# A change to a kernel

A Trainium2 kernel in raw Bass. Each change is traced through the code before it is run; then its result is given, and at the end why.

## The inputs

The reference program's inputs, by name, type and shape:

~~~text
x: float32 [64, 64, 256]
cond_256: float32 [64, 64]
L0_cond_norm_w: float32 [256, 64]
L0_cond_up_w: float32 [2048, 256]
L0_cond_down_w: float32 [256, 1024]
L1_cond_attn_gamma_w: float32 [256, 64]
L1_cond_attn_beta_w: float32 [256, 64]
L1_cond_W_q: float32 [256, 256]
L1_cond_W_k: float32 [256, 256]
L1_cond_W_v: float32 [256, 256]
L1_cond_W_o: float32 [256, 256]
L1_cond_attn_alpha_w: float32 [256, 64]
L1_cond_ffn_gamma_w: float32 [256, 64]
L1_cond_ffn_beta_w: float32 [256, 64]
L1_cond_gate_w: float32 [1024, 256]
L1_cond_hidden_w: float32 [1024, 256]
L1_cond_out_w: float32 [256, 1024]
L1_cond_out_b: float32 [256]
L1_cond_ffn_alpha_w: float32 [256, 64]
L2_cond_Wd: float32 [128, 256]
L2_cond_bd: float32 [128]
L2_cond_Wu: float32 [256, 128]
L2_cond_bu: float32 [256]
L2_cond_Wdd: float32 [32768, 64]
L2_cond_bdd: float32 [32768]
L2_cond_Wdu: float32 [32768, 64]
L2_cond_bdu: float32 [32768]
L3_cond_weight: float32 [256]
L3_cond_bias: float32 [256]
L3_cond_lin_w: float32 [256, 64]
L3_cond_lin_b: float32 [256]
~~~

## The kernel

This version passes the check below. Parts that the changes do not touch are left out, as marked.

~~~python
from contextlib import ExitStack
import numpy as np
import concourse.bass as bass
from concourse import mybir
F32 = mybir.dt.float32
F32R = mybir.dt.float32r
BF16 = mybir.dt.bfloat16
ALU = mybir.AluOpType
ACT = mybir.ActivationFunctionType
AX = mybir.AxisListType
P = 128
B, L, D = 64, 64, 256
TOKENS = B * L
HALVES = D // P
CB = 8
T = CB * L
CHUNKS = TOKENS // T
FF = 1024
# ... lines 19 to 24 stand in the diff
ROUND = 1.5 * 2.0 ** 23
SCALE0, GAMMA_A, BETA_A, ALPHA_A, GAMMA_F, BETA_F, ALPHA_F, SHIFT3 = range(8)
def span(c, n):
    return slice(c * n, (c + 1) * n) if isinstance(c, int) else bass.ds(c * n, n)
def over_tokens(vec):
    shape = list(vec.shape)
# ... lines 31 to 37 stand in the diff
            return stack.enter_context(nc.sbuf_tensor(name, shape, dt))
        def sem(name):
            return ctx.enter_context(nc.semaphore(name))
        bank = [ctx.enter_context(nc.psum_tensor(f"bank{i}", [P, 512], F32)) for i in range(4)]
        score = ctx.enter_context(nc.psum_tensor("score", [P, 4, 512], F32))
        bank += [score[:, i, :] for i in range(4)]
        scratch = nc.dram_tensor("generated", [P, GSTAGES, GCOLS], F32, kind="Internal").ap()
        x = sb(ctx, "x", [P, HALVES, TOKENS])
        cv = sb(ctx, "cv", [P, 8, HALVES, B])
        vec = sb(ctx, "vec", [P, 6, HALVES])
        w2 = sb(ctx, "w2", [P, HALVES])
        ones = sb(ctx, "ones", [P, P])
        mean1 = sb(ctx, "mean1", [P, P])
        ident = sb(ctx, "ident", [P, P])
        eps6 = sb(ctx, "eps6", [P, 2])
        eps5 = sb(ctx, "eps5", [P, 2])
        parity = sb(ctx, "parity", [P, 2])
        raw_a = sb(ctx, "raw_a", [P, 2 * 2048])
        raw_b = sb(ctx, "raw_b", [P, 2048])
        wscale = sb(ctx, "wscale", [P, 4])
        LIN_B, WEIGHT, BIAS, BU, OUT_B, BD = range(6)
        base3 = nc.dram_tensor("base3", [2, 3, GSTAGES * GCOLS], BF16, kind="Internal").ap()
        hsd = sb(ctx, "hsd", [P, P])
        pick = sb(ctx, "pick", [6, P], BF16)
        gb = sb(ctx, "gb", [6, 2, GCOLS], BF16)
        gin = raw_a[:, 2 * GCOLS:4 * GCOLS].rearrange("p (s n) -> p s n", s=2)
        gout = raw_b[:].rearrange("p (s n) -> p s n", s=2)
        raw_ready = sem("raw_ready")
        down_in = sem("down_in")
        x_in = [sem("x_in0"), sem("x_in1"), sem("x_in_rest")]
        base_sent = sem("base_sent")
        gout_sent = [sem("gout_sent0"), sem("gout_sent1")]
        def setup():
            w = ExitStack()
            with w:
                cT = sb(w, "cT", [P, B])
                cW = sb(w, "cW", [COND, 8, D])
                cin = sb(w, "cin", [P, 2, 512])
                cs = sb(w, "cs", [P, 512])
                c3 = sb(w, "c3", [P, 3, 512], BF16)
                pickf = sb(w, "pickf", [6, P])
                small_in = sem("small_in")
                base_in = sem("base_in")
                set_pool = sem("set_pool")
                set_dve = sem("set_dve")
                hs_ready = sem("hs_ready")
                cv_psum = sem("cv_psum")
                cv_dve = sem("cv_dve")
                tanh_ready = sem("tanh_ready")
                c_ready = sem("c_ready")
                xTh = xT.rearrange("(h p) n -> p h n", p=P)
                with nc.Block() as block:
                    @block.sync
                    def _(sp):
                        for dst, src in ((cT[0:COND], condT), (cT[COND:P], condT), (cW[:], condW), (vec[:], vecs), (parity[:], mask)):
# ... lines 93 to 99 stand in the diff
                            sp.dma_start(x[:, :, span(c, T)], xTh[:, :, span(c, T)]).then_inc(x_in[2], 16)
                        sp.wait_ge(c_ready, 6)
                        for h in range(2):
                            sp.dma_start(base3[h].rearrange("i (s n) -> s i n", n=512), c3[h * 64:(h + 1) * 64]).then_inc(base_sent, 16)
                        sp.wait_ge(base_sent, 32)
                    @block.gpsimd
                    def _(pool):
                        nc.gpsimd.memset(ident[:], 0.0).then_inc(set_pool, 1)
                        nc.gpsimd.memset(pickf[:], 1.0).then_inc(set_pool, 1)
                        pool.wait_ge(set_pool, 2)
                        nc.gpsimd.affine_select(out=ident[:], in_=ident[:], compare_op=ALU.not_equal, fill=1.0,
                                                base=0, pattern=[[-1, P]], channel_multiplier=1).then_inc(set_pool, 1)
                        nc.gpsimd.affine_select(out=pickf[:, 0:B], in_=pickf[:, 0:B], compare_op=ALU.is_ge, fill=0.0,
                                                base=2, pattern=[[0, B]], channel_multiplier=-1).then_inc(set_pool, 1)
                        nc.gpsimd.affine_select(out=pickf[:, B:P], in_=pickf[:, B:P], compare_op=ALU.is_ge, fill=0.0,
                                                base=-3, pattern=[[0, B]], channel_multiplier=1).then_inc(set_pool, 1)
                        norm0.pool_sum(pool, 0, True)
                        norm0.pool_newton(pool, 0, True)
                        pool.wait_ge(cv_dve, 3)
                        norm0.pool_gamma(pool, 0)
                        norm0.pool_sum(pool, 1)
                    @block.vector
                    def _(dve):
                        nc.vector.memset(hsd[:], 0.0).then_inc(hs_ready, 1)
                        nc.vector.memset(ones[:], 1.0).then_inc(set_dve, 1)
                        nc.vector.memset(mean1[:], 1.0 / D).then_inc(set_dve, 1)
                        for tile, eps in ((eps6, 1e-6), (eps5, 1e-5)):
                            nc.vector.memset(tile[:, 0:1], eps).then_inc(set_dve, 1)
                            nc.vector.memset(tile[:, 1:2], eps / 2).then_inc(set_dve, 1)
                        dve.wait_ge(small_in, 80)
                        dve.wait_ge(hs_ready, 1)
                        for h in range(2):
                            at = slice(h * COND, (h + 1) * COND)
                            nc.vector.tensor_scalar(hsd[at, at], cT[at], 0.1, None, ALU.mult).then_inc(hs_ready, 1)
                        dve.wait_ge(cv_psum, 1)
                        nc.vector.tensor_scalar(cv[:, 0].rearrange("p h b -> p (h b)"), bank[4][:, 0:128], 1.0, None,
                                                ALU.add).then_inc(cv_dve, 1)
                        nc.vector.tensor_copy(cv[:, 1:4].rearrange("p v h b -> p (v h b)"), bank[4][:, 128:512]).then_inc(cv_dve, 1)
                        nc.vector.tensor_copy(cv[:, 4:7].rearrange("p v h b -> p (v h b)"), bank[5][:, 0:384]).then_inc(cv_dve, 1)
                        dve.wait_ge(tanh_ready, 2)
                        nc.vector.tensor_tensor(w2[:], vec[:, WEIGHT, :], vec[:, WEIGHT, :], ALU.mult).then_inc(cv_dve, 1)
                        for h in range(HALVES):
                            nc.vector.tensor_scalar(cv[:, SHIFT3, h], cv[:, SHIFT3, h], vec[:, BIAS, h:h + 1],
                                                    vec[:, WEIGHT, h:h + 1], ALU.add, ALU.mult).then_inc(cv_dve, 1)
                        dve.wait_ge(cv_dve, 6)
                        for h in range(HALVES):
                            nc.vector.tensor_scalar(cv[:, SHIFT3, h], cv[:, SHIFT3, h], vec[:, BIAS, h:h + 1], None,
                                                    ALU.add).then_inc(cv_dve, 1)
                        dve.wait_ge(set_pool, 5)
                        nc.vector.tensor_copy(pick[:], pickf[:]).then_inc(hs_ready, 1)
                        def split(n):
                            split_weights(None, dve, raw_a[:], up_hi, up_lo, by_tile[n:n + 4], uph_ready, upl_ready, n)
# ... lines 152 to 158 stand in the diff
                            dve.wait_ge(c_ready, 2 * i + 1)
                            nc.vector.tensor_copy(c3[:, i], cs[:]).then_inc(c_ready, 1)
                            if i < 2:
                                dve.wait_ge(c_ready, 2 * i + 2)
                                nc.vector.tensor_tensor(cs[:], cs[:], c3[:, i], ALU.subtract).then_inc(c_ready, 1)
                        norm0.dve_lo(dve, 0, 0)
                    @block.scalar
                    def _(act):
                        act.wait_ge(small_in, 80)
                        act.wait_ge(cv_psum, 1)
                        act.wait_ge(cv_dve, 3)
                        for h in range(HALVES):
                            nc.scalar.activation(cv[:, SHIFT3, h], bank[5][:, 384 + h * B:384 + (h + 1) * B], ACT.Tanh,
                                                 bias=vec[:, LIN_B, h:h + 1]).then_inc(tanh_ready, 1)
                        act.wait_ge(x_in[0], 16)
                        norm0.act_square(act, 0, True)
                        norm0.act_read(act, 0, True)
                        norm0.act_root(act, 0)
                        act.wait_ge(raw_ready, 16)
                        split_weights(act, None, raw_a[:], up_hi, up_lo, by_tile, uph_ready, upl_ready)
                        act.wait_ge(x_in[1], 16)
                        norm0.act_square(act, 1)
                        norm0.act_hi(act, 0, 0)
                        norm0.act_read(act, 1)
                        norm0.act_root(act, 1)
                    @block.tensor
                    def _(pe):
                        pe.wait_ge(small_in, 80)
                        for v in range(8):
                            for h in range(HALVES):
                                at = (v % 4) * 128 + h * 64
                                mm = nc.tensor.matmul(bank[4 + v // 4][:, at:at + B], cW[:, v, h * P:(h + 1) * P], cT[0:COND],
                                                      start=True, stop=True)
                        mm.then_inc(cv_psum, 1)
                        pe.wait_ge(cv_dve, 3)
                        pe.wait_ge(tanh_ready, 2)
                        norm0.pe_mean(pe, 0, True)
                        norm0.pe_mean(pe, 1)
        class InverseRoot:
            def __init__(self, s, name, eps, ms, ms_ready, used, shared=None):
                self.eps, self.ms, self.ms_ready, self.used = eps, ms, ms_ready, used
                self.base = 0
                if shared is not None:
                    self.mse, self.y0, self.y15, self.nt, self.rinv = shared.mse, shared.y0, shared.y15, shared.nt, shared.rinv
                    self.y0_ready, self.newton = shared.y0_ready, shared.newton
                    return
                self.mse = sb(s, name + "_mse", [P, T])
                self.y0 = sb(s, name + "_y0", [P, T])
                self.y15 = sb(s, name + "_y15", [P, T])
                self.nt = sb(s, name + "_nt", [P, T])
# ... lines 209 to 211 left out
            def read(self, c):
                return (self.base + c) * 3 + 1
            def act_read(self, act, c, first=False):
                at = self.base + c
# ... lines 216 to 218 left out
                nc.scalar.activation(self.mse[:], self.ms, ACT.Identity, bias=self.eps[:, 1:2], scale=0.5).then_inc(self.y0_ready, 1)
            def act_root(self, act, c):
                at = self.base + c
# ... lines 222 to 225 left out
            def pool_newton(self, pool, c, first=False):
                at = self.base + c
# ... lines 228 to 236 left out
        class Norm(InverseRoot):
            def __init__(self, s, name, gamma, beta, ms_bank, shared=None, base=0, n_base=0):
# ... lines 239 to 242 left out
                self.base, self.n_base = base, n_base
# ... lines 244 to 258 left out
            def next_layer(self, gamma, beta, ms_bank):
                return Norm(ctx, "norm", gamma, beta, ms_bank, self, self.base + CHUNKS, self.normed(CHUNKS - 1))
            def by_bank(self, ms_bank):
                return Norm(ctx, "norm", self.gamma, self.beta, ms_bank, self, self.base, self.n_base)
            def act_square(self, act, c, first=False):
                if not first:
                    act.wait_ge(self.sqs_ready, self.base + c)
                nc.scalar.activation(self.sq[:], x[:, :, span(c, T)], ACT.Square).then_inc(self.sq_ready, 1)
            def pool_sum(self, pool, c, first=False):
                pool.wait_ge(self.sq_ready, self.base + c + 1)
                if not first:
                    pool.wait_ge(self.ms_ready, self.base + c)
                nc.gpsimd.tensor_tensor(self.sqs[:], self.sq[:, 0], self.sq[:, 1], ALU.add).then_inc(self.sqs_ready, 1)
            def pe_mean(self, pe, c, first=False):
                pe.wait_ge(self.sqs_ready, self.base + c + 1)
# ... lines 274 to 276 left out
            def dve_scale(self, dve, c, first=False):
                dve.wait_ge(self.newton, (self.base + c) * 4 + 4)
                if not first:
                    dve.wait_ge(self.hi_ready, self.base + c)
                    dve.wait_ge(self.lo_ready, self.base + c)
                nc.vector.tensor_tensor(self.n[:], x[:, :, span(c, T)], over_second(self.rinv[:], HALVES),
                                        ALU.mult).then_inc(self.xr_ready, 1)
            def pool_gamma(self, pool, c):
                pool.wait_ge(self.xr_ready, self.base + c + 1)
                n4 = self.n[:].rearrange("p h (b t) -> p h b t", b=CB)
                nc.gpsimd.tensor_tensor(n4, n4, over_tokens(cv[:, self.gamma, :, span(c, CB)]), ALU.mult).then_inc(self.n_ready, 1)
                if self.beta is not None:
                    pool.wait_ge(self.n_ready, self.n_base + c * 2 + 1)
                    nc.gpsimd.tensor_tensor(n4, n4, over_tokens(cv[:, self.beta, :, span(c, CB)]), ALU.add).then_inc(self.n_ready, 1)
# ... lines 291 to 295 left out
            def pool_lo(self, pool, c, par):
                pool.wait_ge(self.hi_ready, self.base + c + 1)
                nc.gpsimd.tensor_tensor(self.lo[:, par], self.n[:], self.hi[:, par].bitcast(F32),
                                        ALU.subtract).then_inc(self.lo_ready, 1)
            def dve_lo(self, dve, c, par):
                dve.wait_ge(self.hi_ready, self.base + c + 1)
                nc.vector.tensor_tensor(self.lo[:, par], self.n[:], self.hi[:, par].bitcast(F32),
                                        ALU.subtract).then_inc(self.lo_ready, 1)
            def pe_ready(self, pe, c):
                pe.wait_ge(self.lo_ready, self.base + c + 1)
# ... lines 306 to 309 left out
        def split_weights(act, dve, raw, hi, lo, columns, hi_sem, lo_sem, before=0):
# ... lines 311 to 327 left out
        tern = sb(layer0_weights, "tern", [P, 8, D], BF16)
# ... lines 329 to 333 left out
        def layer0():
            s = ExitStack()
            with s:
                early_a = norm_a.by_bank(norm0.ms)
                g = sb(s, "g", [P, 2, T])
                h = sb(s, "h", [P, 2, MT, T])
                q = sb(s, "q", [P, MT, T], BF16)
                mx = sb(s, "mx", [P, T])
                diag = sb(s, "diag", [P, 2, 4, P])
                tok = sb(s, "tok", [P, 3, 4])
                r_sb = sb(s, "r_sb", [P, T])
                s_sb = sb(s, "s_sb", [P, T])
                ys = sb(s, "ys", [P, HALVES, T])
                gate_ready = sem("l0_gate")
                val_ready = sem("l0_val")
                g_ready = sem("l0_g")
                h_ready = sem("l0_h")
                mx_ready = sem("l0_mx")
                mxT_ready = sem("l0_mxT")
                tok_ready = sem("l0_tok")
                diag_ready = sem("l0_diag")
                r_psum = sem("l0_r_psum")
                rs_ready = sem("l0_rs_sb")
                hr_ready = sem("l0_hr")
                q_ready = sem("l0_q")
                y_ready = sem("l0_y")
                ysc_ready = sem("l0_ysc")
                y_done = sem("l0_y_done")
                wround = h[:, 1, 0:4].rearrange("p m t -> p (m t)")
                gin_ready = [sem("gin_ready0"), sem("gin_ready1")]
                gen_psum = sem("gen_psum")
                gen_act = sem("gen_act")
                def schedule(engine_iter, fori):
                    engine_iter(0, 0, "cnr")
                    engine_iter(1, 1, "cpnrg")
                    with fori(1, 3, 1) as i:
                        for par in range(2):
                            engine_iter(i * 2 + par, par, "cpynrg")
                    engine_iter(6, 0, "cpynrg")
                    engine_iter(7, 1, "cpynrg")
                    engine_iter(8, 0, "pyng")
                    engine_iter(9, 1, "y")
                def early(c, n):
                    return isinstance(c, int) and c < n
                def norm_of(c):
                    return (early_a, c - CHUNKS) if isinstance(c, int) and c >= CHUNKS else (norm0, c)
                with nc.Block() as block:
                    @block.sync
                    def _(sp):
                        sp.dma_start(raw_a[:, 0:2048].rearrange("p (k n) -> p k n", k=2), qkvoT).then_inc(raw_ready, 16)
                        gen_base = base3.rearrange("h i n -> (h i) n")
# ... lines 385 to 391 stand in the diff
                            sp.dma_start(scratch[:, s], gout[:, par]).then_inc(gout_sent[par], 16)
                        load(0, 0, True)
                        load(1, 1, True)
                        with sp.Fori(1, GSTAGES // 2, 1) as i:
                            for par in range(2):
                                load(i * 2 + par, par, False)
                                send(i * 2 + par - 2, par)
                        send(GSTAGES - 2, 0)
                        send(GSTAGES - 1, 1)
                        sp.wait_ge(raw_ready, 32)
                    @block.gpsimd
                    def _(pool):
                        def it(c, par, what):
                            if "n" in what:
                                n, k = norm_of(c + 1)
                                n.pool_newton(pool, k)
                                n, k = norm_of(c + 1)
                                n.pool_gamma(pool, k)
                            if "r" in what:
                                n, k = norm_of(c + 2)
                                n.pool_sum(pool, k)
                        schedule(it, pool.Fori)
                    @block.scalar
                    def _(act):
                        def gelu(c, m):
                            act.wait_ge(gate_ready, c * 8 + m + 1)
                            if not (isinstance(c, int) and c * 8 + m < 2):
                                act.wait_ge(h_ready, c * 8 + m - 1)
                            nc.scalar.activation(g[:, m % 2], bank[2 * (m % 2)][:], ACT.Gelu).then_inc(g_ready, 1)
                        def generated(c, m):
                            g_at = (c - 1) * 8 + m
                            act.wait_ge(gen_psum, g_at + 1)
                            if early(c, 2):
                                if m == 0:
                                    act.wait_ge(wq, 4)
                            if m % 2 == 0 and not (early(c, 2) and m < 4):
                                act.wait_ge(gout_sent[m // 2 % 2], (c - 1) * 32 + m // 4 * 16)
                            nc.scalar.activation(gout[:, m // 2 % 2, m % 2 * 512:(m % 2 + 1) * 512], bank[5], ACT.Copy).then_inc(gen_act, 1)
                        def it(c, par, what):
                            if "c" not in what and "p" in what:
                                act.wait_ge(val_ready, CHUNKS * 8)
                                act.wait_ge(raw_ready, 32)
                                split_weights(act, None, raw_a[:], (k0_hi,), (k0_lo,), (0, 512, 1024, 1536), wh_ready, wl_ready)
                            for m in range(MT):
                                if "c" in what:
                                    gelu(c, m)
                                if m == 0 and not early(c, 2):
                                    generated(c - 1, 7)
                                if m > 0 and "g" in what:
                                    generated(c, m - 1)
                                if m == 1 and early(c, 1):
# ... lines 443 to 465 left out
                    def _(dve):
# ... lines 467 to 517 left out
                                                    ALU.mult).then_inc(hr_ready, 1)
                            dve.wait_ge(hr_ready, c * 4 + i + 1)
                            nc.vector.tensor_scalar(q[:, m2], h[:, par, m2], ROUND, -ROUND, ALU.add, ALU.add).then_inc(q_ready, 1)
                        def leave(c):
                            for t in range(HALVES):
                                dve.wait_ge(y_ready, c * 2 + t + 1)
                                nc.vector.tensor_tensor(ys[:, t], bank[6 + t], s_sb[:], ALU.mult).then_inc(ysc_ready, 1)
                                dve.wait_ge(ysc_ready, c * 2 + t + 1)
                                xs = x[:, t, span(c, T)]
                                nc.vector.tensor_tensor(xs, xs, ys[:, t], ALU.add).then_inc(y_done, 1)
                        def it(c, par, what):
                            if "p" in what:
                                token_max(c - 1, 1 - par)
                            if "c" not in what and "p" not in what:
                                split_weights(None, dve, raw_a[:], (k0_hi,), (k0_lo,), (0, 512, 1024, 1536), wh_ready, wl_ready)
                            for m in range(MT):
                                if early(c, 1) and m >= 4:
                                    quantize_weights(m - 4)
                                if "c" in what:
                                    if m == 0 and "y" in what:
                                        dve.wait_ge(q_ready, c * 4 - 4)
                                    gated(c, par, m)
                                if m == 0 and "y" in what:
                                    dve.wait_ge(rs_ready, c * 2 - 2)
                                    leave(c - 2)
                                if m == 1 and "p" in what:
                                    token_scales(c - 1)
                                if m == 2 and "n" in what:
                                    n, k = norm_of(c + 1)
                                    n.dve_scale(dve, k)
                                if m >= 4 and m < 7 and "p" in what:
                                    quantize(c - 1, 1 - par, m - 4)
                                if m == 6 and "p" in what:
                                    quantize(c - 1, 1 - par, 3)
                                if m == (4 if "c" in what else 7) and "n" in what:
                                    n, k = norm_of(c + 1)
                                    n.dve_lo(dve, k, 1 - par)
                        schedule(it, dve.Fori)
                    @block.tensor
                    def _(pe):
                        def hidden(c, par, m):
                            if m == 0:
                                norm0.pe_ready(pe, c)
                            if not (isinstance(c, int) and c * 8 + m < 2):
                                pe.wait_ge(h_ready, c * 8 + m - 1)
                            for off, done, to in ((FF, gate_ready, bank[2 * (m % 2)]), (0, val_ready, bank[2 * (m % 2) + 1])):
                                at = slice(off + m * P, off + (m + 1) * P)
                                for k in range(HALVES):
                                    mm = product(to[:], up_hi[k][:, at], up_lo[k][:, at], norm0.hi[:, par, k],
                                                 norm0.lo[:, par, k], k == 0, k == 1)
                                mm.then_inc(done, 1)
# ... lines 569 to 575 stand in the diff
                                pe.wait_ge(gen_act, (c - 1) * 8 + m)
                            nc.tensor.matmul(bank[5], hsd[:], gin[:, s_par, half], start=True, stop=False)
                            nc.tensor.matmul(bank[5], pick[:], gb[:, s_par, half], start=False, stop=True).then_inc(gen_psum, 1)
                        def it(c, par, what):
                            for m in range(MT):
                                if "c" in what:
                                    hidden(c, par, m)
                                if m == 1 and "p" in what:
                                    pe.wait_ge(mx_ready, c)
                                    pe.wait_ge(norm0.y0_ready, norm0.read(c + 1))
                                    if "y" in what:
                                        pe.wait_ge(tok_ready, c * 3 - 3)
                                    for i in range(4):
                                        mm = nc.tensor.transpose(bank[4][:, i * P:(i + 1) * P], mx[:, i * P:(i + 1) * P], ident[:])
                                    mm.then_inc(mxT_ready, 1)
                                if m == 6 and "r" in what:
                                    if "p" in what:
                                        pe.wait_ge(tok_ready, c * 3 - 2)
                                    n, k = norm_of(c + 2)
                                    n.pe_mean(pe, k)
                                if m == 3 and early(c, 1):
                                    pe.wait_ge(wsum_ready, 1)
                                    nc.tensor.matmul(bank[5][:, 0:1], mean1[:], wscale[:, 0:1], start=True, stop=True).then_inc(wmean, 1)
                                if m == 3 and "p" in what:
                                    pe.wait_ge(diag_ready, c * 8)
                                    if "y" in what:
                                        pe.wait_ge(y_done, c * 2 - 2)
                                    for j in range(2):
                                        nc.tensor.matmul(bank[6 + j], ones[:], diag[:, j].rearrange("p i t -> p (i t)"),
                                                         start=True, stop=True).then_inc(r_psum, 1)
                                if "g" in what:
                                    generate(c, m)
                            if "p" in what:
                                pe.wait_ge(wq, 6)
                                pe.wait_ge(rs_ready, c * 2)
                                for k in range(MT):
                                    if k % 2 == 0:
                                        pe.wait_ge(q_ready, c * 4 + k // 2 - 3)
                                    for t in range(HALVES):
                                        mm = nc.tensor.matmul(bank[6 + t], tern[:, k, t * P:(t + 1) * P], q[:, k],
                                                              start=(k == 0), stop=(k == MT - 1))
                                        if k == MT - 1:
                                            mm.then_inc(y_ready, 1)
                        schedule(it, pe.Fori)
        def attention():
            s = ExitStack()
            with s:
                early_f = norm_f.by_bank(norm_a.ms)
                w = [a[:].rearrange("p (k m n) -> p k m n", k=2, m=4) for a in (k0_hi, k0_lo)]
                qT = sb(s, "qT", [P, 2, 2, HALVES, T], BF16)
                kB = sb(s, "kB", [P, 2, 2, HALVES, CB, 2 * L], BF16)
                km = sb(s, "km", [P, 2, CB, 2, L])
                vT = sb(s, "vT", [P, 2, 4, D], BF16)
                vB = sb(s, "vB", [P, 2, 2, CB, D], BF16)
# ... lines 630 to 665 left out
                with nc.Block() as block:
                    @block.sync
                    def _(sp):
                        sp.dma_start(raw_a[:].rearrange("p (k n) -> p k n", k=2), ffT).then_inc(raw_ready, 16)
                        for par in range(2):
                            sp.wait_ge(gout_sent[par], 16 * (GSTAGES // 2))
                        sp.dma_start(raw_b[:].rearrange("p (k n) -> p k n", k=8), outT).then_inc(raw_ready, 16)
                        sp.wait_ge(raw_ready, 64)
                    @block.gpsimd
                    def _(pool):
# ... lines 676 to 685 left out
                        def add_output(c, t):
                            pool.wait_ge(ysc_ready, c * 2 + t + 1)
                            xs = x[:, t, span(c, T)]
# ... lines 689 to 815 left out
                    def _(dve):
# ... lines 817 to 849 left out
                        def shift(c, half, j):
# ... lines 851 to 873 left out
                        def leave(c, t):
                            dve.wait_ge(y_ready, c * 2 + t + 1)
                            dve.wait_ge(snorm, c * 2 + 2)
                            nc.vector.tensor_tensor(yt[:, t].rearrange("p (b k) -> p b k", b=CB),
                                                    bank[1][:].rearrange("p (b k) -> p b k", b=CB),
                                                    over_tokens(cv[:, ALPHA_A, t, span(c, CB)]), ALU.mult).then_inc(ysc_ready, 1)
# ... lines 880 to 885 left out
                        def it(c, par, what):
# ... lines 887 to 891 left out
                            if "p" in what:
                                shift(c - 1, 1, 0)
                                turned(c - 1, 0, 1)
                                shift(c - 1, 1, 1)
# ... lines 896 to 914 left out
                            if "c" in what:
                                maxima(c, 0, 1)
                                shift(c, 0, 0)
                            if "p" in what:
                                turned(c - 1, 1, 1)
                            if "c" in what:
                                shift(c, 0, 1)
# ... lines 922 to 942 left out
                    def _(pe):
                        def project(c, par, what_, i):
# ... lines 945 to 950 left out
                            else:
                                for j in range(2):
                                    at = slice((2 * i + j) * P, (2 * i + j + 1) * P)
                                    part = to[:, j * D:(j + 1) * D]
# ... lines 955 to 986 left out
                        def scores(c, par, half, i):
# ... lines 988 to 994 left out
                            for n, (pq, pk) in enumerate(((0, 0), (0, 1), (1, 0))):
                                for e in range(2):
                                    b = half * 4 + pair * 2 + e
                                    for g in range(4):
                                        rows = slice(32 * g, 32 * g + 32)
                                        mm = nc.tensor.matmul(
                                            score[e * L:(e + 1) * L, g, pair * 256 + t * P:pair * 256 + (t + 1) * P],
                                            qT[rows, par, pq, t, b * L:(b + 1) * L], kB[rows, par, pk, t, b],
# ... lines 1003 to 1122 left out
        def load_generated(sp, c, par):
            rows = scratch.rearrange("(h b) q n -> h b (q n)", h=2)[:, span(c, CB)]
            half = BN * D // 2
            for h in range(2):
                sp.dma_start(wd[:, par, h], rows[h, :, 0:half].rearrange("b (p n) -> p b n", n=BN)).then_inc(w_ready[par], 16)
            for h in range(2):
                sp.dma_start(wu[h * 64:(h + 1) * 64, par],
                             rows[h, :, half:2 * half].rearrange("b (p n) -> p b n", n=D)).then_inc(w_ready[par], 16)
        def feed_forward():
            s = ExitStack()
            with s:
# ... lines 1134 to 1159 left out
                with nc.Block() as block:
                    @block.sync
                    def _(sp):
                        sp.wait_ge(fh_ready, 8)
                        sp.wait_ge(fl_ready, 8)
                        for c in range(2):
                            load_generated(sp, c, c)
                        for par in range(2):
                            sp.wait_ge(w_ready[par], 64)
# ... lines 1169 to 1209 left out
                    def _(dve):
# ... lines 1211 to 1222 left out
                        def leave(c):
                            dve.wait_ge(used, c * 8 + 8)
                            for t in range(HALVES):
                                nc.vector.scalar_tensor_tensor(
                                    out=ys[:, t].rearrange("p (b k) -> p b k", b=CB), in0=bank[6 + t].rearrange("p (b k) -> p b k", b=CB),
                                    scalar=vec[:, OUT_B, t:t + 1], in1=over_tokens(cv[:, ALPHA_F, t, span(c, CB)]),
                                    op0=ALU.add, op1=ALU.mult).then_inc(ysc_ready, 1)
                            for t in range(HALVES):
                                dve.wait_ge(ysc_ready, c * 2 + t + 1)
                                xs = x[:, t, span(c, T)]
# ... lines 1233 to 1291 left out
        def bottleneck():
            s = ExitStack()
            with s:
# ... lines 1295 to 1320 left out
                with nc.Block() as block:
                    @block.sync
                    def _(sp):
                        def load(c, par):
                            sp.wait_ge(up_ready, c * 2 - 2)
                            load_generated(sp, c, par)
                        def send(c, par):
                            sp.wait_ge(o_ready, c * 2 + 2)
                            for h in range(HALVES):
                                sp.dma_start(out[h * P:(h + 1) * P, span(c, T)], o[:, par, h]).then_inc(sent[par], 16)
# ... lines 1331 to 1338 left out
                        for par in range(2):
                            sp.wait_ge(sent[par], 16 * CHUNKS)
# ... lines 1341 to 1347 left out
                    def _(act):
                        def take(c, par):
                            if not early(c, 2):
                                act.wait_ge(z_ready, c * 2 - 2)
                            nc.scalar.activation(x_now[:, par], x[:, :, span(c, T)], ACT.Copy).then_inc(xs_ready, 1)
                        take(0, 0)
                        def it(c, par, what):
# ... lines 1355 to 1357 left out
                            if "c" in what:
# ... lines 1359 to 1361 left out
                                nc.scalar.activation(down[:], bank[0][:], ACT.Relu, bias=vec[:, BD, 0:1]).then_inc(relu_ready, 1)
# ... lines 1363 to 1381 left out
                    def _(dve):
                        def it(c, par, what):
# ... lines 1384 to 1404 left out
                            if "o" in what:
# ... lines 1406 to 1408 left out
                                for t in range(HALVES):
                                    nc.vector.scalar_tensor_tensor(
                                        out=o[:, par, t].rearrange("p (b k) -> p b k", b=CB),
                                        in0=zc[:, par, t].rearrange("p (b k) -> p b k", b=CB), scalar=w2[:, t:t + 1],
                                        in1=over_tokens(cv[:, SHIFT3, t, span(c - 2, CB)]), op0=ALU.mult, op1=ALU.add).then_inc(o_ready, 1)
                        schedule(it, dve.Fori)
                    @block.tensor
                    def _(pe):
                        def it(c, par, what):
                            if "c" in what:
                                pe.wait_ge(w_ready[par], (c - par + 2) * 16 * 2)
                                pe.wait_ge(xs_ready, c + 1)
                                if not early(c, 1):
                                    pe.wait_ge(relu_ready, c)
                                for b in range(CB):
                                    at = slice(b * L, (b + 1) * L)
                                    for k in range(HALVES):
                                        mm = nc.tensor.matmul(bank[0][:, at], wd[:, par, k, b], x_now[:, par, k, at],
                                                              start=(k == 0), stop=(k == 1))
                                mm.then_inc(down_ready, 1)
                            if "p" in what:
                                pe.wait_ge(zs_ready, c)
                                if "o" in what:
                                    pe.wait_ge(zc_ready, c - 1)
                                nc.tensor.matmul(bank[3][:], mean1[:], zs[:], start=True, stop=True).then_inc(mean_ready, 1)
                            if "c" in what:
                                pe.wait_ge(relu_ready, c + 1)
                                if not early(c, 1):
                                    pe.wait_ge(z_ready, c * 2)
                                for t in range(HALVES):
                                    for b in range(CB):
                                        at = slice(b * L, (b + 1) * L)
                                        mm = nc.tensor.matmul(bank[1 + t][:, at], wu[:, par, b, t * P:(t + 1) * P], down[:, at],
                                                              start=True, stop=True)
                                    mm.then_inc(up_ready, 1)
                            if "p" in what:
                                pe.wait_ge(sq_ready, c)
                                if "o" in what:
                                    pe.wait_ge(root.y0_ready, root.read(c - 2))
                                for k in range(HALVES):
                                    mm = nc.tensor.matmul(bank[4], mean1[:], sq[:, k], start=(k == 0), stop=(k == 1))
                                mm.then_inc(var_ready, 1)
                        schedule(it, pe.Fori)
        with layer0_weights:
            setup()
            layer0()
        attention()
        wu = sb(ctx, "wu", [P, 2, CB, D])
        feed_forward()
        bottleneck()
def kernel(**inputs):
    import concourse.bacc as _bacc
    from concourse.bass_utils import run_bass_kernel_spmd as _run
    a = {k: np.asarray(v) for k, v in inputs.items()}
    def k_tiles(w):
# ... lines 1464 to 1476 stand in the diff
        "xT": a["x"].reshape(TOKENS, D).T,
        "condT": a["cond_256"].T,
        "condW": np.stack([a[k] for k in ("L0_cond_norm_w", "L1_cond_attn_gamma_w", "L1_cond_attn_beta_w", "L1_cond_attn_alpha_w",
                                          "L1_cond_ffn_gamma_w", "L1_cond_ffn_beta_w", "L1_cond_ffn_alpha_w", "L3_cond_lin_w")]).transpose(2, 0, 1),
        "vecs": np.stack([halves(a["L3_cond_lin_b"]), halves(a["L3_cond_weight"]), halves(a["L3_cond_bias"]),
# ... lines 1482 to 1488 stand in the diff
        "ffT": np.concatenate([k_tiles(a["L1_cond_gate_w"]), k_tiles(a["L1_cond_hidden_w"])], 2),
        "outT": k_tiles(a["L1_cond_out_w"]),
    }
    arrays = {k: np.ascontiguousarray(v) for k, v in arrays.items()}
    nc = _bacc.Bacc("TRN2", target_bir_lowering=False, num_devices=1)
    args = {k: nc.dram_tensor("in_" + k, v.shape, mybir.dt.from_np(v.dtype), kind="ExternalInput").ap() for k, v in arrays.items()}
    out = nc.dram_tensor("out_T", (D, TOKENS), F32, kind="ExternalOutput").ap()
    build(nc, out=out, **args)
    r = _run(nc, [{"in_" + k: v for k, v in arrays.items()}], core_ids=[0])
    return np.ascontiguousarray(r.results[0]["out_T"].T).reshape(B, L, D)
~~~

## The check

Each version is built for the chip and then run in the instruction-level simulator with its race detector on. The run must end, and the outputs must be finite and agree with the reference within bounds. A version can fail by a data race, a semaphore race, a deadlock, NaN or inf, wrong values, a read of memory that it has not written, or a refusal by the build. The simulator fills memory that was never written with NaN and refuses most reads of bytes that still belong to an earlier tile. The race detector takes semaphore waits and drains, with what follows from them, as order. Queue order serves between TensorE's matmuls and transposes, except in the row-tile case below; on another engine it does not order a compute instruction's write after an earlier compute instruction's read, whatever the distance. It also counts as data races, when nothing orders them, two engines on one PSUM bank and 32-partition quadrant, reads included; two matmuls from different row tiles of one tiling mode into one bank and quadrant; and two Pool instructions in which different Q7 cores both read or both write the same 16 partitions, the cores being counted from each operand's start partition. A wait on an engine's compute instruction covers its earlier compute instructions. Most reads of SBUF or PSUM bytes last written under another tensor's name are refused, padding included.

## Change 1, to the kernel above

~~~diff
--- before.py
+++ after.py
@@ -19,6 +19,7 @@
 MT = FF // P
 BN = 128
 COND = 64
+GK = COND + 2
 GCOLS = 1024
 GSTAGES = 2 * BN * D // (2 * GCOLS)
 GSTEPS = 2 * GSTAGES
@@ -31,7 +32,7 @@
     return vec.unsqueeze(len(shape)).broadcast_to(shape + [L])
 def over_second(tile, n):
     return tile.unsqueeze(1).broadcast_to([tile.shape[0], n, tile.shape[1]])
-def build(nc, xT, condT, condW, vecs, mask, genW, genC, upT, downT, qkvoT, ffT, outT, out):
+def build(nc, xT, condT, condW, vecs, mask, genW, upT, downT, qkvoT, ffT, outT, out):
     ctx = ExitStack()
     with ctx:
         def sb(stack, name, shape, dt=F32):
@@ -93,7 +94,10 @@
                             sp.dma_start(dst, src).then_inc(small_in, 16)
                         sp.dma_start(x[:, :, 0:T], xTh[:, :, 0:T]).then_inc(x_in[0], 16)
                         sp.dma_start(raw_a[:].rearrange("p (k n) -> p k n", k=2), upT).then_inc(raw_ready, 16)
-                        sp.dma_start(cin[:], genC).then_inc(base_in, 16)
+                        for h in range(2):
+                            for j in range(2):
+                                sp.dma_start(cin[h * 64:(h + 1) * 64, j].rearrange("(s k) n -> s k n", k=2),
+                                             genW[GK - 1 - j, :, h].rearrange("s (k n) -> s k n", k=2)).then_inc(base_in, 16)
                         sp.dma_start(x[:, :, T:2 * T], xTh[:, :, T:2 * T]).then_inc(x_in[1], 16)
                         sp.dma_start(raw_b[:].rearrange("p (k n) -> p k n", k=8), downT).then_inc(down_in, 16)
                         for c in range(2, CHUNKS):
@@ -152,7 +156,7 @@
                         split(0)
                         norm0.dve_scale(dve, 0, True)
                         split(4)
-                        dve.wait_ge(base_in, 16)
+                        dve.wait_ge(base_in, 64)
                         nc.vector.scalar_tensor_tensor(out=cs[:], in0=cin[:, 1], scalar=0.1, in1=cin[:, 0],
                                                        op0=ALU.mult, op1=ALU.add).then_inc(c_ready, 1)
                         for i in range(3):
@@ -385,7 +389,8 @@
                         def load(s, par, first):
                             if not first:
                                 sp.wait_ge(gen_psum, s * 2 - 2)
-                            sp.dma_start(gin[:, par], genW[:, span(s, GCOLS)]).then_inc(gin_ready[par], 16)
+                            for h in range(2):
+                                sp.dma_start(gin[h * COND:(h + 1) * COND, par], genW[0:COND, s, h]).then_inc(gin_ready[par], 16)
                             sp.dma_start(gb[:, par], gen_base[:, span(s, GCOLS)]).then_inc(gin_ready[par], 16)
                         def send(s, par):
                             sp.wait_ge(gen_act, s * 2 + 2)
@@ -569,7 +574,7 @@
                         def generate(c, m):
                             s_par, half = m // 2 % 2, slice(m % 2 * 512, (m % 2 + 1) * 512)
                             if m % 2 == 0:
-                                pe.wait_ge(gin_ready[s_par], (c - 1) * 64 + m // 4 * 32 + 32)
+                                pe.wait_ge(gin_ready[s_par], (c - 1) * 96 + m // 4 * 48 + 48)
                             if early(c, 2) and m == 0:
                                 pe.wait_ge(wq, 3)
                             else:
@@ -1464,13 +1469,11 @@
         return w.T.reshape(w.shape[1] // P, P, w.shape[0]).transpose(1, 0, 2)
     def halves(v):
         return v.reshape(HALVES, P).T
-    gen, base, shift = [], [], []
-    for w, bias, mid in ((a["L2_cond_Wdd"].reshape(BN, D, COND).transpose(2, 1, 0), a["L2_cond_bdd"].reshape(BN, D).T, a["L2_cond_Wd"].T),
-                         (a["L2_cond_Wdu"].reshape(D, BN, COND).transpose(2, 1, 0), a["L2_cond_bdu"].reshape(D, BN).T, a["L2_cond_Wu"].T)):
-        gen.append(w.reshape(COND, 2, -1).transpose(1, 0, 2).reshape(P, -1))
-        base.append(mid.reshape(2, -1, 512))
-        shift.append(bias.reshape(2, -1, 512))
-    at_rows = [np.concatenate(v, 1).reshape(P, 512) for v in (base, shift)]
+    gen = []
+    for w, bias, base, mid in ((a["L2_cond_Wdd"].reshape(BN, D, COND).transpose(2, 1, 0), a["L2_cond_bdd"].reshape(BN, D).T, a["L2_cond_Wd"].T, None),
+                               (a["L2_cond_Wdu"].reshape(D, BN, COND).transpose(2, 1, 0), a["L2_cond_bdu"].reshape(D, BN).T, a["L2_cond_Wu"].T, None)):
+        rows = np.concatenate([w.reshape(COND, -1), bias.reshape(1, -1), base.reshape(1, -1)])
+        gen.append(rows.reshape(GK, 2, GSTAGES // 2, GCOLS).transpose(0, 2, 1, 3))
     odd = (np.arange(P) // 16 % 2).astype(np.float32)
     bd = a["L2_cond_bd"].reshape(P, 1)
     arrays = {
@@ -1482,7 +1485,6 @@
                           halves(a["L2_cond_bu"]), halves(a["L1_cond_out_b"]), np.concatenate([bd, bd], 1)], 1),
         "mask": np.stack([1 - odd, odd], 1),
         "genW": np.concatenate(gen, 1),
-        "genC": np.stack(at_rows, 1),
         "upT": k_tiles(a["L0_cond_up_w"]),
         "downT": k_tiles(a["L0_cond_down_w"]),
         "qkvoT": np.concatenate([k_tiles(a["L1_cond_W_" + k]) for k in "qkvo"], 2),
~~~

### Trace

Step 1. Hunks in order.
- Constants: `GK = COND + 2` = 66.
- `build` loses the argument `genC`.
- Setup, sync queue: one DMA into `cin` becomes four, each with `base_in` +16. The destination is `cin[h*64:(h+1)*64, j]` viewed as `(s k) n -> s k n`. The source is `genW[GK - 1 - j, :, h]`.
- DVE: the `base_in` wait goes from 16 to 64.
- `load`: one `gin` DMA becomes two of 64 partitions, each with `gin_ready[par]` +16.
- `generate`: the wait uses 96, 48 and 48 in place of 64, 32 and 32.
- Host: `genW` becomes 4-D and carries bias and base rows. `genC` disappears.

Step 2. Host shapes. `GSTAGES` = 2·128·256/2048 = 32. For `Wdd`, `w` is (64, 256, 128), which gives rows (64, 32768). `bias` is (256, 128) flattened, and `base` is `Wd.T` flattened. The tuple unpacks as w, bias, base, None, so `mid` is None and unused. `rows` is (66, 32768), reshaped to (66, 2, 16, 1024) and transposed to (66, 16, 2, 1024). Two of these concatenated on axis 1 give (66, 32, 2, 1024). Row 64 is bias and row 65 is base.

Step 3. Are the weight values the same? Old partition h·64+r, stage s held `w[r]` at flat offset h·16384 + s·1024 for s below 16, then the second matrix. New `genW[0:64, s, h]` reads the same offset with shape (64, 1024). The destination `gin[h*64:(h+1)*64, par]` is also (64, 1024). The loaded values are identical.

Step 4. Is a register value legal as the plain index `s` beside integer `h`? The loop passes `i * 2 + par`. The printed `scratch[:, s]` in `send` already indexes a DRAM tensor with such an expression. The index form closes there.

Step 5. `gin_ready` counts. Each load now adds 16+16+16 = 48 on its parity. At c=1, m=0, parity 0, the wait is 48, which is stage 0. At m=2, parity 1 waits 48, stage 1. At m=4, parity 0 waits 48+48 = 96, stage 2. At c=4, m=0, the wait is 3·96+48 = 336, which is seven loads of parity 0, the seventh being stage 12 = (4-1)·4. At c=8, m=6, the wait is 672+96 = 768 = 16·48, the last load of parity 1. Every threshold is a full count.

Could a later load fill an earlier count? `load(s)` first waits `gen_psum >= s*2-2`. Stage s-2 contributes increments 2(s-2)+1 and 2(s-2)+2 = 2s-2, so both of its products are complete, and PE had already waited for that slot's full count. At most one load per parity semaphore is open. The same wait orders the overwrite of `gin[:, par]` and `gb[:, par]` after their reads. The two halves write disjoint partitions.

Step 6. `base_in`: four DMAs of 16 give 64, and DVE waits for 64, so partial increments cannot release it. `cin[:, 0]` receives row 65 (base) and `cin[:, 1]` row 64 (bias), matching `scalar=0.1, in1=cin[:, 0]`. In intention the values agree: old row h·64 + 2s + k held 512 columns of half h, and the new source with k=2 supplies columns k·512 of stage s.

Step 7. Does the `cin` destination actually reach those partitions? `cin` is `[P, 2, 512]` fp32, a row of 1024 elements or 4096 bytes. The view of 64 partitions as `s k n` is [[2048, 32], [1024, 2], [1, 512]]. Dimension 0 steps two partitions, and dimension 1 steps one whole partition. The source is [[2048, 32], [512, 2], [1, 512]]. It cannot fold `s` and `k` together without splitting differently from `n`, so the pattern really needs three dimensions on the source side. The destination's s and k could fold arithmetically to 64 partitions, but no printed line folds them.

The Trainium skill's page "DMA: Bandwidth & Descriptors" states that an SBUF-side DMA pattern whose non-leading dimension steps whole partitions builds and runs but mis-addresses. The partition comes from dimension 0 only, and later steps run on inside that partition's row. The destination has no DGE shape register visible, since all indices here are Python integers, so the stated exemption is not shown to apply.

Step 8. Following that rule for h=0, j=0: s=0, k=0 writes partition 0, bytes 0 to 2047 of `cin`. s=0, k=1 should write partition 1 but writes partition 0 at +4096 bytes, past the end of `cin`. By allocation order that would be `cs`, though the allocator's placement is not printed. s=1 goes to partition 2, and s=31 to partition 62. With h=1, the even partitions 64 to 126 are reached. For j=1 the stray run starts at 2048+4096 = 6144, which would be in `c3`. So odd partitions of `cin` are written by none of the four DMAs, and the removed single DMA `cin[:], genC` was their only other writer in the printed lines.

Step 9. The first reader is `scalar_tensor_tensor(out=cs[:], in0=cin[:, 1], ..., in1=cin[:, 0])` on all 128 partitions. Odd partitions hold bytes never written under `cin`. The simulator either refuses the read or sees NaN there. The stray writes finish before the `base_in` count of 64, so DVE's own writes of `cs` and `c3` come after them; no race precedes the read.

Step 10. Remaining places. The source reads of row 64 or 65 are inside 66 rows. `genC` has no remaining printed use. The four added SP DMAs precede the `x_in[1]` load and only delay it. The stationary `hsd` and moving `gin` still span 128 partitions, so the products keep their shapes. SBUF size does not change.

Step 11. Weighing. Counts, host layout and slot reuse hold. The one fault is the `(s k) n -> s k n` destination of `cin`. Under the stated DMA rule it is met on every schedule, first as a read of unwritten odd partitions of `cin`, with stray bytes past its row. The residual chance of passing lies in the destination being folded into one partition dimension, or addressed flat, before execution. The forecast is a read of memory never written, or equally an access out of bounds.

Verdict before the run: it reads memory that it has not written, or goes out of bounds (chance of passing: 42 in 100).

### Result

The version was refused by the build.

~~~text
AssertionError: Cannot rearrange SBTensorHandle or PSumTensorHandle across different partitions
  line 1498, in kernel: build(nc, out=out, **args)
  line 1458, in build: setup()
  line 91, in setup: @block.sync
  line 99, in _: sp.dma_start(cin[h * 64:(h + 1) * 64, j].rearrange("(s k) n -> s k n", k=2),
~~~

## Trying a fix

Step 7 found it: the view `(s k) n -> s k n` of `cin` at line 99 crosses partitions, and the build refuses it. A repair needs contiguous partition ranges for each `k`; the store to `base3` must then restore the order, and both counts double.

~~~diff
--- before.py
+++ after.py
@@ -97,6 +97,7 @@
                         for h in range(2):
                             for j in range(2):
-                                sp.dma_start(cin[h * 64:(h + 1) * 64, j].rearrange("(s k) n -> s k n", k=2),
-                                             genW[GK - 1 - j, :, h].rearrange("s (k n) -> s k n", k=2)).then_inc(base_in, 16)
+                                for k in range(2):
+                                    sp.dma_start(cin[h * 64 + k * 32:h * 64 + (k + 1) * 32, j],
+                                                 genW[GK - 1 - j, :, h, k * 512:(k + 1) * 512]).then_inc(base_in, 16)
                         sp.dma_start(x[:, :, T:2 * T], xTh[:, :, T:2 * T]).then_inc(x_in[1], 16)
                         sp.dma_start(raw_b[:].rearrange("p (k n) -> p k n", k=8), downT).then_inc(down_in, 16)
@@ -105,6 +106,8 @@
                         sp.wait_ge(c_ready, 6)
                         for h in range(2):
-                            sp.dma_start(base3[h].rearrange("i (s n) -> s i n", n=512), c3[h * 64:(h + 1) * 64]).then_inc(base_sent, 16)
-                        sp.wait_ge(base_sent, 32)
+                            for k in range(2):
+                                sp.dma_start(base3[h].rearrange("i (s k n) -> k s i n", k=2, n=512)[k],
+                                             c3[h * 64 + k * 32:h * 64 + (k + 1) * 32]).then_inc(base_sent, 16)
+                        sp.wait_ge(base_sent, 64)
                     @block.gpsimd
                     def _(pool):
@@ -157,5 +160,5 @@
                         norm0.dve_scale(dve, 0, True)
                         split(4)
-                        dve.wait_ge(base_in, 64)
+                        dve.wait_ge(base_in, 128)
                         nc.vector.scalar_tensor_tensor(out=cs[:], in0=cin[:, 1], scalar=0.1, in1=cin[:, 0],
                                                        op0=ALU.mult, op1=ALU.add).then_inc(c_ready, 1)
~~~

Partition h·64+k·32+s now holds half k of stage s. The DVE work on `cin`, `cs` and `c3` is per partition, and the store puts each row at s·1024+k·512, so `base3` keeps its order. Eight loads give 128 and four stores give 64. The risks are the split of `base3` into three factors and a later fault in the 4-D `genW` loads with a register index. Both look small. Chance of passing: 88 in 100.

The patched version passed the check.

The run confirms that the loads and stores split by `k` build and that the simulator accepts the counts 128 and 64; the patched version was not run on a chip. The patch cures the fault for the check and keeps the whole change, at the price of four more loads and two more stores. "A repair needs contiguous partition ranges for each `k`" is too strict, and "must then restore the order, and both counts double" holds only for the split by `k`. With `cin`, `cs` and `c3` reshaped to 1024-column rows, one partition per stage and half, there would be no `k` to split.

## Why change 1 failed

The deciding rule is the builder's own, stated by the assertion: the view of an SBUF or PSUM tensor may not be rearranged across partitions. It fits the Trainium skill's page "SBUF — State Buffer", where an operand's partitions come from dim 0 alone; that this is the builder's reason is an inference. Before the change, the host laid `genC` out in 128 rows, so `cin[:]` was filled without any rearrange.

On a chip. The build refuses this version, so no program exists and nothing reaches a chip.

The trace in hindsight. Step 7 found the right line and the right property: "dimension 1 steps one whole partition". It then took from the DMA page that such a pattern "builds and runs but mis-addresses", and assumed that this builder would construct the view. The message shows that `rearrange` refuses it while `setup()` is still being traced.

The printed code gave a hint. The printed SBUF rearranges, such as `raw_a[:].rearrange("p (k n) -> p k n", k=2)` and `gout` with `"p (s n) -> p s n"`, leave `p` whole and in front; only DRAM tensors such as `xT` and `scratch` have their first axis split. That contrast should have put a refusal ahead of a run.

Steps 8, 9 and 11 therefore describe events that this version never reaches: stray bytes, unwritten odd partitions and a refused read. Step 10 speaks of four added DMAs, but they replace one, so the queue gains three there. The shapes in step 2 and the counts in step 5 recount correctly, and the patched version, which passed, keeps both.

To carry over. When a DMA is reshaped to match a new DRAM layout, check whether any `rearrange` on the SBUF side splits the partition axis or otherwise rearranges across partitions; this builder refuses such a view at once, so that comes before any reasoning about misplaced bytes.
